# A change to a kernel

A Trainium2 kernel in raw Bass. Each change is traced through the code before it is run; then its result is given, and at the end why.

## The inputs

From the reference program:

~~~python
kernel_name = 'mk_adj_seq_d1_adj_512_87d4fe'
~~~

The reference program's inputs, by name, type and shape:

~~~text
x: float32 [8192, 512]
adj: int32 [8192, 8192]
L0_gnn_W: float32 [512, 64]
L0_gnn_a: float32 [128, 1]
L0_gnn_fc_w: float32 [512, 64]
L0_gnn_fc_b: float32 [512]
L0_gnn_ln1_g: float32 [512]
L0_gnn_ln1_b: float32 [512]
L0_gnn_ln2_g: float32 [512]
L0_gnn_ln2_b: float32 [512]
L0_gnn_fc1_w: float32 [1024, 512]
L0_gnn_fc1_b: float32 [1024]
L0_gnn_fc2_w: float32 [512, 1024]
L0_gnn_fc2_b: float32 [512]
~~~

## The kernel

This version passes the check below. Parts that the changes do not touch are left out, as marked.

~~~python
from contextlib import ExitStack
import numpy as np
import concourse.bass as bass
from concourse import mybir
ALU = mybir.AluOpType
ACT = mybir.ActivationFunctionType
AX_X = mybir.AxisListType.X
RMAX = bass.bass_isa.ReduceOp.max
F32 = mybir.dt.float32
F32R = mybir.dt.float32r
BF16 = mybir.dt.bfloat16
I32 = mybir.dt.int32
P = 128
N = 8192
D = 512
F = D // 8
HID = 2 * D
SLOPE = 0.2
EPS = 1e-5
KT = D // P
HT = HID // P
NT = N // P
BLK = 512
NB = N // BLK
TB = BLK // P
PAIR = 2
NQ = NT // PAIR
RA = 4
RM = 2
RX = 4
SUB = 256
NS = BLK // SUB
TS = SUB // P
GROUP_CHAIN = 2
EPI_CHAIN = 6
MLP_CHAIN = 2
FC1_AT = (0, 0, 1, 2, 4, 6, 7, 9)
GELU_AT = (0, 1, 3, 6, 6, 9, 10, 11)
SPLIT_AT = (2, 4, 4, 7, 10, 11, 12, 13)
FC2_AT = (3, 6, 7, 9, 11, 11, 13, 14)
FC_AT = (5, 8)
X2_AT = (6, 9)
XN_AT = (6, 12)
XT_AT = (9, 12)
HI_AT = (10, 14)
LO_AT = (11, 15)
Y_AT = 15
STORE_AT = 5
LOAD_AT = 6
BIAS_AT = 6
HALF = NQ // NS
BIAS_MM_AT = 5
FC1_PREP_AT = 7
STAGE2_AT = 15
FC2_PREP_AT = 16
ROWS_AT = 24
BIAS3_AT = 26
def gat_layer(nc, x, adj_tiles, w, a, fc_wt, fc_b, ln1_g, ln1_b, ln2_g, ln2_b,
              fc1_wt, fc1_b, fc2_wt, fc2_b, ident_in, out):
    ctx = ExitStack()
    with ctx:
        def sb(name, shape, dt):
            return ctx.enter_context(nc.sbuf_tensor(name, shape, dt))
        def bank(name):
            return ctx.enter_context(nc.psum_tensor(name, [P, 512], F32))
        def sem(name):
            return ctx.enter_context(nc.semaphore(name))
        def early(names, shape):
            with ExitStack() as own:
                return [own.enter_context(nc.sbuf_tensor(name, shape, F32))[:, :, :] for name in names]
        xin = early([f"xin{i}" for i in range(RX)], [P, TB, D])
        wpos = sb("wpos", [P, NT, 2 * F], F32R)
        wneg = sb("wneg", [P, NT, 2 * F], F32R)
        full = early(["full_pos", "full_neg"], [P, NT, F])
# ... lines 75 to 85 left out
        ident = sb("ident", [P, P], F32)
        ones = sb("ones", [P, P], F32)
        negd = sb("negd", [P, NT], F32)
        den_pos = sb("den_pos", [P, NT, 3], BF16)
        den_neg = sb("den_neg", [P, NT, 3], BF16)
        mean_wh = sb("mean_wh", [P, 1], F32)
# ... lines 92 to 98 left out
        KIB = 256
        arena = sb("arena", [P, 46 * KIB], F32)
        def part(start, kib):
            return arena[:, start * KIB:(start + kib) * KIB]
# ... lines 103 to 105 left out
        ht = part(16, 8).rearrange("p (k n) -> p k n", k=KT)
        wht = part(24, 2)
        wh_all = part(26, 16).rearrange("p (t f) -> p t f", t=NT)
        sact = part(16, 2)[0:NT, 0:3 * P].rearrange("p (c n) -> p c n", c=3)
        adj_ring = part(0, 16).bitcast(I32).rearrange("p (r n) -> p r n", r=RA)
        sign_ring = part(16, 4).bitcast(BF16).rearrange("p (r n) -> p r n", r=RM)
        s_bc = part(20, 4).rearrange("p (r n) -> p r n", r=2)
# ... lines 113 to 123 left out
        small = part(42, 4)
        wsb = small[:, 0:KT * F].rearrange("p (k f) -> p k f", k=KT)
        a2 = sb("a2", [F, 2], F32)
        g1 = sb("g1", [P, KT], F32)
        b1 = sb("b1", [P, KT], F32)
        g2 = sb("g2", [P, KT], F32)
        b2 = sb("b2", [P, KT], F32)
        fc1b = sb("fc1b", [P, HT], F32)
        small = small[:, KT * F:].rearrange("p (a n) -> p a n", n=NT)
        sd = small[:, 0:2, :]
        sac = small[:, 2:5, :]
        cols = small[:, 5:9, :]
        bd = small[:, 9:11, :]
        dmax = sb("dmax", [P, 2], F32)
        warm = sb("warm", [P, 2], F32)
        no_nb = sb("no_nb", [P, TB], F32)
        den1 = sb("den1", [P, TB], F32)
        rden = sb("rden", [P, TB], F32)
        sac_dram = nc.dram_tensor("sac_dram", (3, N), F32, kind="Internal").ap()
        banks = [bank(f"bank{i}") for i in range(8)]
        ps_t = banks[0:4]
        ps_wht = banks[4:6]
        ps_whj, ps_misc = banks[6:8]
        ps_sd = ps_whj[:, TB * F:]
        ps_pos, ps_neg, ps_den, ps_x = banks[0:4]
        ps_f = banks[4:6]
        ps_y = banks[6:8]
        consts_in = sem("consts_in")
# ... lines 152 to 155 left out
        hi_copied = sem("hi_copied")
        full_made = sem("full_made")
# ... lines 158 to 162 left out
        xin_in = [sem(f"xin_in{i}") for i in range(RX)]
        xin_free = sem("xin_free")
# ... lines 165 to 168 left out
        xt1 = sem("xt1")
        h1 = sem("h1")
        wht_ps = sem("wht_ps")
        wht_sb = sem("wht_sb")
        whj_ps = sem("whj_ps")
        whj_sb = sem("whj_sb")
        dmax_part = sem("dmax_part")
        dmax_all = sem("dmax_all")
        cols_set = sem("cols_set")
        exps_set = sem("exps_set")
        sact_ps = sem("sact_ps")
        sact_sb = sem("sact_sb")
        sac_out = sem("sac_out")
        mean_ps = sem("mean_ps")
        split_chain = sem("split_chain")
        phase1_done = sem("phase1_done")
        adj_in = [sem(f"adj_in{i}") for i in range(RA)]
        adj_free = sem("adj_free")
        s_in = [sem("s_in0"), sem("s_in1")]
        s_free = sem("s_free")
        ac_in = sem("ac_in")
        ac_free = sem("ac_free")
        sign_made = sem("sign_made")
        signed = sem("signed")
# ... lines 193 to 226 left out
        CONSTS = 10
        def has_store(ib, half):
            return not isinstance(ib, int) or 0 <= 2 * ib - 4 + half < 2 * NB - 2
# ... lines 230 to 236 left out
            emit(NB + 1, 1, False, ((True, False), (False, False)))
        @block.sync
        def _(sp):
            for dst, src in ((ident[:, :], ident_in),
                             (wsb, w.rearrange("(k p) n -> p k n", p=P)),
                             (a2[:, :], a),
                             (g1[:, :], ln1_g), (b1[:, :], ln1_b), (g2[:, :], ln2_g), (b2[:, :], ln2_b),
                             (fc1b[:, :], fc1_b),
                             (fcw2[0:F, :], fc_wt), (fcw2[F:P, :], fc_wt)):
                sp.dma_start(dst, src).then_inc(consts_in, 16)
            xg = x.rearrange("(g t p) n -> g p t n", t=TB, p=P)
            with sp.Fori(0, NB // RX) as gi:
                for par in range(RX):
                    g = gi * RX + par
                    sp.wait_ge(xin_free, g + 1)
                    sp.dma_start(xin[par], xg[bass.ds(g, 1)].rearrange("g p t n -> (g p) t n")
                                 ).then_inc(xin_in[par], 16)
            def load_adj(ib, q):
                sp.wait_ge(adj_free, ib * NQ + (q + 1))
                sp.dma_start(adj_ring[:, q % RA, :],
                             adj_tiles[bass.ds(ib, 1), q].rearrange("b p n -> (b p) n")
                             ).then_inc(adj_in[q % RA], 16)
            for q in range(RA):
                load_adj(0, q)
            sp.wait_ge(sact_sb, 3)
            for c in range(3):
                sp.dma_start(sac_dram[c].rearrange("(t p) -> t p", p=P), sact[:, c, :]).then_inc(sac_out, 16)
            sp.wait_ge(sac_out, 48)
            sp.dma_start(s_bc[:, 0, :], sac_dram[0:1, 0:BLK].broadcast_to([P, BLK])).then_inc(s_in[0], 16)
            xs = x.rearrange("(n t p) d -> n p t d", t=TS, p=P)
            os_ = out.rearrange("(n t p) d -> n p t d", t=TS, p=P)
            def block_sp(ib, par, attn, steps):
                first = isinstance(ib, int) and ib == 0
                for q in range(NQ):
                    half, c = divmod(q, HALF)
                    back, front = steps[half]
                    n = 2 * ib - 3 + half
                    if attn and not (first and q < RA):
                        load_adj(ib, q)
                    if first and q == RA:
                        sp.wait_ge(phase1_done, 1)
                        sp.dma_start(stage1, fc1_wt.rearrange("(k p) n -> p k n", p=P)).then_inc(stage1_in, 16)
                    if first and q == STAGE2_AT:
                        sp.wait_ge(stage1_read, 1)
                        sp.dma_start(stage2, fc2_wt.rearrange("(k p) n -> p k n", p=P)).then_inc(stage2_in, 16)
                    if first and q == ROWS_AT:
                        sp.wait_ge(stage2_read, 1)
                        sp.dma_start(fcb_bc, fc_b.broadcast_to([P, D])).then_inc(rows_in, 16)
                        sp.dma_start(xn[0:3, :], fc2_b.broadcast_to([3, D])).then_inc(rows_in, 16)
                    if attn and q == 3 * HALF // 4:
                        sp.wait_ge(ac_free, ib + 1)
                        for k, dst in ((1, a_bc), (2, c_bc)):
                            sp.dma_start(dst, sac_dram[k:k + 1, bass.ds(ib * BLK, BLK)]
                                         .broadcast_to([P, BLK])).then_inc(ac_in, 16)
                        sp.wait_ge(s_free, ib + 1)
                        nxt = (ib + 1) % NB
# ... lines 293 to 314 left out
        def _(pool):
            pool.memset(warm[:, :], 0.0).then_inc(consts_set, 1)
            pool.memset(ones[:, :], 1.0).then_inc(consts_set, 1)
            pool.memset(minus_half[:, :], -0.5).then_inc(consts_set, 1)
            pool.wait_ge(consts_set, 4)
            with pool.Fori(0, NB // 2) as gi:
                for par in range(2):
                    pool.wait_ge(var1, gi * 2 + (par + 1))
                    pool.tensor_tensor(rstd_2[:, par, :], var_eps[:, :], minus_half[:, :], ALU.pow
                                       ).then_inc(rstd1, 1)
            pool.wait_ge(dmax_part, 1)
            pool.partition_all_reduce(dmax[:, 1:2], dmax[:, 0:1], P, RMAX).then_inc(dmax_all, 1)
            pool.wait_ge(phase1_done, 1)
            def block_pool(ib, par, attn, steps):
                for half in range(NS):
                    back, front = steps[half]
                    n = 2 * ib - 3 + half
                    odd = half % 2
                    for c in range(HALF):
                        if front and c == BIAS_AT:
                            if isinstance(ib, int) and ib == 1:
                                pool.wait_ge(rows_in, 32)
                            pool.wait_ge(x_in[odd], ib * 16)
                            for t in range(TS):
                                pool.tensor_tensor(x2[odd][:, t, :], x2[odd][:, t, :], fcb_bc, ALU.add
                                                   ).then_inc(xb_made, 1)
                        for t in range(TS):
                            if front and c == X2_AT[t]:
                                pool.wait_ge(var2, n * TS + (TS + t + 1))
                                pool.tensor_tensor(rstd[:, t:t + 1], var_eps[:, t:t + 1],
                                                   minus_half[:, t:t + 1], ALU.pow).then_inc(rstd2, 1)
                        for h in range(HT):
                            if back and c == SPLIT_AT[h]:
                                pool.wait_ge(mhi_made, n * HT + (h + 1))
                                pool.tensor_tensor(m_lo[:, h % 2, :], gl[:, h % 2, :],
                                                   m_hi[:, h % 2, :].bitcast(F32), ALU.subtract
                                                   ).then_inc(m_made, 1)
            blocks(pool, block_pool)
        @block.scalar
        def _(act):
            act.sem_inc(masks, 2 * RM)
            act.sem_inc(whj_sb, 2)
            act.sem_inc(gelu_made, 2)
            act.wait_ge(consts_in, 16 * CONSTS)
            act.wait_ge(consts_set, 4)
            with act.Fori(0, NB // 2) as gi:
                for par in range(2):
                    g = gi * 2 + par
                    for k in range(KT):
                        act.wait_ge(xt1, g * KT + (k + 1))
                        act.activation(ht[:, k, :], ps_t[k][:, :], ACT.Identity, bias=b1[:, k:k + 1],
                                       scale=g1[:, k:k + 1]).then_inc(h1, 1)
                    act.wait_ge(wht_ps, g + 1)
                    act.wait_ge(whj_ps, g + 1)
                    act.copy(wht[0:F, :], ps_wht[par][0:F, :]).then_inc(wht_sb, 1)
                    act.wait_ge(whj_ps, g + 2)
                    act.copy(wh_all[:, bass.ds(g * TB, TB), :],
                             ps_whj[:, 0:TB * F].rearrange("p (t f) -> p t f", t=TB)).then_inc(whj_sb, 1)
                    act.copy(sd[:, :, bass.ds(g * TB, TB)],
                             ps_sd[:, 0:2 * TB].rearrange("p (t c) -> p c t", c=2)).then_inc(whj_sb, 1)
            act.wait_ge(cols_set, 4)
            act.activation(bd[:, 0, :], cols[:, 0, :], ACT.Exp).then_inc(exps_set, 1)
            act.activation(bd[:, 1, :], cols[:, 0, :], ACT.Exp, scale=SLOPE).then_inc(exps_set, 1)
            act.activation(sac[:, 1, :], cols[:, 2, :], ACT.Exp, scale=1 - SLOPE).then_inc(exps_set, 1)
            act.activation(sac[:, 2, :], cols[:, 3, :], ACT.Exp, scale=SLOPE - 1).then_inc(exps_set, 1)
            act.copy(sac[:, 0, :], sd[:, 0, :]).then_inc(exps_set, 1)
            act.wait_ge(full_made, 1)
            act.copy(wpos[:, :, 0:F], full[0]).then_inc(hi_copied, 1)
            act.wait_ge(sact_ps, 1)
            for c in range(3):
                act.copy(sact[:, c, :], ps_misc[0:NT, c * P:(c + 1) * P]).then_inc(sact_sb, 1)
            act.wait_ge(full_made, 2)
            act.copy(wneg[:, :, 0:F], full[1]).then_inc(hi_copied, 1)
            act.wait_ge(phase1_done, 1)
            def block_act(ib, par, attn, steps):
                act.activation(warm[:, 1:2], warm[:, 0:1], ACT.Gelu)
                for q in range(NQ):
                    half, c = divmod(q, HALF)
                    back, front = steps[half]
                    n = 2 * ib - 3 + half
                    if attn:
                        act.wait_ge(signed, ib * NQ + (q + 1))
                        act.wait_ge(masks_free, ib * NQ + (q + 1))
                        src = sign_ring[:, q % RM, :]
                        act.activation(mpos[:, q % RM, :], src, ACT.Relu, scale=2.0).then_inc(masks, 1)
                        act.activation(mneg[:, q % RM, :], src, ACT.Relu, scale=-2.0).then_inc(masks, 1)
                    for h in range(HT):
                        if back and c == GELU_AT[h]:
                            act.wait_ge(f_ps, n * HT + (h + 2))
                            act.wait_ge(m_made, n * HT + (h + 1))
                            act.activation(gl[:, h % 2, :], ps_f[h % 2][:, 0:SUB], ACT.Gelu,
                                           bias=fc1_bias[:, h:h + 1]).then_inc(gelu_made, 1)
                    for t in range(TS):
                        if front and c == HI_AT[t]:
                            act.wait_ge(xt2, n * TS + (TS + t + 2))
                            if t == 0:
                                act.wait_ge(f_ps, n * HT + (HT + 1))
                            act.copy(h2_hi[:, :, t * P:(t + 1) * P],
                                     ps_x[:, :].rearrange("p (k n) -> p k n", k=KT)).then_inc(h2hi_made, 1)
            blocks(act, block_act)
        @block.vector
        def _(dve):
            dve.memset(mean_wh[:, :], 0.0).then_inc(consts_set, 1)
            dve.sem_inc(xin_free, RX)
            dve.sem_inc(adj_free, RA)
            dve.sem_inc(ac_free, 1)
            dve.sem_inc(s_free, 1)
            dve.sem_inc(m_made, 2)
# ... lines 423 to 450 left out
            dve.wait_ge(whj_sb, 2 * NB + 2)
            dve.tensor_reduce(dmax[:, 0:1], sd[:, 1, :], AX_X, ALU.max).then_inc(dmax_part, 1)
            dve.tensor_scalar(negd[:, :], sd[:, 1, :], -1.0, None, ALU.mult).then_inc(split_chain, 1)
            dve.wait_ge(dmax_all, 1)
            dve.tensor_scalar(cols[:, 0, :], sd[:, 1, :], dmax[:, 1:2], None, ALU.subtract).then_inc(cols_set, 1)
            dve.tensor_scalar(cols[:, 1, :], sd[:, 0, :], dmax[:, 1:2], None, ALU.add).then_inc(cols_set, 1)
            dve.tensor_scalar(cols[:, 2, :], sd[:, 0, :], dmax[:, 1:2], 0.0, ALU.add, ALU.min).then_inc(cols_set, 1)
            dve.tensor_scalar(cols[:, 3, :], sd[:, 0, :], dmax[:, 1:2], 0.0, ALU.add, ALU.max).then_inc(cols_set, 1)
            dve.wait_ge(exps_set, 2)
            for c in range(2):
                dve.tensor_tensor(full[c], wh_all, bd[:, c, :].unsqueeze(2).broadcast_to([P, NT, F]), ALU.mult
                                  ).then_inc(full_made, 1)
            dve.wait_ge(exps_set, 5)
            step = 1
            for c, wdst, ddst in ((0, wpos, den_pos), (1, wneg, den_neg)):
                fac, rest = bd[:, c, :], cols[:, c, :]
                dve.tensor_copy(ddst[:, :, 0], fac).then_inc(split_chain, 1)
                step += 1
                dve.wait_ge(split_chain, step)
                dve.tensor_tensor(rest, fac, ddst[:, :, 0], ALU.subtract).then_inc(split_chain, 1)
                step += 1
                dve.wait_ge(split_chain, step)
                dve.tensor_copy(ddst[:, :, 1], rest).then_inc(split_chain, 1)
                step += 1
                dve.wait_ge(split_chain, step)
                dve.tensor_tensor(ddst[:, :, 2], rest, ddst[:, :, 1], ALU.subtract).then_inc(split_chain, 1)
                dve.wait_ge(hi_copied, c + 1)
                dve.tensor_tensor(wdst[:, :, F:2 * F], full[c], wdst[:, :, 0:F].bitcast(F32), ALU.subtract
                                  ).then_inc(split_chain, 1)
                step += 2
            dve.wait_ge(mean_ps, 1)
            dve.tensor_scalar(mean_wh[0:F, :], ps_wht[0][0:F, 0:1], 1.0 / N, None, ALU.mult).then_inc(split_chain, 1)
            dve.memset(ps_den[:, :], 0.0).then_inc(split_chain, 1)
            dve.wait_ge(split_chain, step + 2)
            dve.wait_ge(sac_out, 48)
            dve.sem_inc(phase1_done, 1)
            def prepare(q):
                if q == FC1_PREP_AT:
                    dve.wait_ge(bias_mm, 1)
                    dve.tensor_tensor(fc1_bias[:, :], ps_y[0][:, 0:HT], fc1b[:, :], ALU.add).then_inc(prep_chain, 1)
                    for k in range(KT):
                        dve.tensor_scalar(stage1[:, k, :], stage1[:, k, :], g2[:, k:k + 1], None, ALU.mult
                                          ).then_inc(prep_chain, 1)
                if q == FC1_PREP_AT + 2:
                    dve.wait_ge(prep_chain, 5)
                    dve.tensor_copy(fc1_hi[:, :, :], stage1).then_inc(prep_chain, 1)
                if q == FC1_PREP_AT + 4:
                    dve.wait_ge(prep_chain, 6)
                    dve.tensor_tensor(fc1_lo[:, :, :], stage1, fc1_hi[:, :, :].bitcast(F32), ALU.subtract
                                      ).then_inc(stage1_read, 1)
                if q == FC2_PREP_AT:
                    dve.wait_ge(stage2_in, 16)
                    dve.tensor_copy(fc2_hi[:, :, :], stage2).then_inc(prep_chain, 1)
                if q == FC2_PREP_AT + 2:
                    dve.wait_ge(prep_chain, 7)
                    dve.tensor_tensor(fc2_lo[:, :, :], stage2, fc2_hi[:, :, :].bitcast(F32), ALU.subtract
                                      ).then_inc(stage2_read, 1)
                if q == BIAS3_AT:
                    dve.wait_ge(rows_in, 32)
                    dve.memset(ones3, 1.0).then_inc(bias_chain, 1)
                    for p3 in range(3):
                        dve.tensor_copy(tail3, xn[0:3, :]).then_inc(bias_chain, 1)
                        dve.wait_ge(bias_chain, 1 + 3 * p3 + 1)
                        if p3 == 0:
                            dve.tensor_scalar(bias3[0:3, :], tail3, ident[0:3, 0:1], None, ALU.mult
                                              ).then_inc(bias_chain, 1)
                        else:
                            dve.scalar_tensor_tensor(out=bias3[0:3, :], in0=tail3, scalar=ident[0:3, p3:p3 + 1],
                                                     in1=bias3[0:3, :], op0=ALU.mult, op1=ALU.add
                                                     ).then_inc(bias_chain, 1)
                        dve.tensor_tensor(xn[0:3, :], xn[0:3, :], tail3, ALU.subtract).then_inc(bias_chain, 1)
                        dve.wait_ge(bias_chain, 1 + 3 * p3 + 3)
                    dve.sem_inc(bias3_made, 1)
            def s_loads(ib, par):
                if isinstance(ib, int):
                    return (ib // 2 + 1) * 16
                return (ib - par) * 8 + 16
            def sign(ib, par, q):
                dve.wait_ge(masks, ib * (2 * NQ) + (2 * q + 2))
                for u in range(PAIR):
                    j = PAIR * q + u
                    ins = dve.tensor_scalar(sign_ring[:, q % RM, u * BLK:(u + 1) * BLK], s_bc[:, par, :],
                                            negd[:, j:j + 1], 0.5, ALU.is_ge, ALU.subtract)
                ins.then_inc(sign_made, 1)
                if q == NQ - 1:
                    dve.wait_ge(sign_made, ib * NQ + NQ)
                    dve.sem_inc(s_free, 1)
            def mask_sign(ib, q):
# ... lines 539 to 541 left out
                dve.scalar_tensor_tensor(out=sign_ring[:, q % RM, :], in0=adj_ring[:, q % RA, :], scalar=0.0,
                                         in1=sign_ring[:, q % RM, :], op0=ALU.is_gt, op1=ALU.mult
                                         ).then_inc(signed, 1)
                dve.wait_ge(signed, k + 1)
                dve.sem_inc(adj_free, 1)
            def epilogue(ib, q):
                e = ib * EPI_CHAIN
                if q == 0:
                    dve.wait_ge(attn_ps, ib + 1)
                    dve.wait_ge(ac_in, ib * 32 + 32)
                    dve.wait_ge(comb_free, ib + 1)
                    dve.tensor_tensor(comb, a_bc, ps_pos[:, :], ALU.mult).then_inc(epi_chain, 1)
                    dve.tensor_tensor(tmp, c_bc, ps_neg[:, :], ALU.mult).then_inc(epi_chain, 1)
                    dve.wait_ge(epi_chain, e + 1)
                    h = P // 2
                    dve.tensor_tensor(a_bc[0:h, :], a_bc[0:h, :], ps_den[0:h, :], ALU.mult).then_inc(den_parts, 1)
                    dve.tensor_tensor(a_bc[h:P, :], c_bc[h:P, :], ps_den[h:P, :], ALU.mult).then_inc(den_parts, 1)
                if q == 1:
                    dve.wait_ge(den_parts, ib * 2 + 2)
                    dve.sem_inc(attn_ps_free, 1)
                    dve.wait_ge(epi_chain, e + 2)
                    dve.tensor_tensor(comb, comb, tmp, ALU.add).then_inc(epi_chain, 1)
                if q == 3:
                    dve.wait_ge(den_col, ib + 1)
                    dve.tensor_scalar(no_nb[:, :], ps_x[:, 0:TB], 0.0, None, ALU.is_equal).then_inc(epi_chain, 1)
                    dve.wait_ge(epi_chain, e + 4)
                    dve.tensor_tensor(den1[:, :], no_nb[:, :], ps_x[:, 0:TB], ALU.add).then_inc(epi_chain, 1)
                    dve.wait_ge(epi_chain, e + 5)
                    dve.sem_inc(den_col_read, 1)
                    dve.reciprocal(rden[:, :], den1[:, :]).then_inc(epi_chain, 1)
                if q == 5:
                    dve.wait_ge(den_sum, ib + 1)
                    dve.tensor_scalar(c_bc, ps_x[:, :], 0.0, None, ALU.is_equal).then_inc(den_read, 1)
                    dve.wait_ge(den_read, ib + 1)
                    dve.wait_ge(epi_chain, e + 6)
                    dve.scalar_tensor_tensor(out=comb, in0=c_bc, scalar=mean_wh[:, 0:1], in1=comb,
                                             op0=ALU.mult, op1=ALU.add).then_inc(comb_made, 1)
                    dve.wait_ge(comb_made, ib + 1)
                    dve.sem_inc(ac_free, 1)
# ... lines 581 to 604 left out
            def gelu_high(n, h):
                dve.wait_ge(gelu_made, n * HT + (h + 3))
                dve.wait_ge(m_free, n * HT + (h + 1))
                dve.tensor_copy(m_hi[:, h % 2, :], gl[:, h % 2, :]).then_inc(mhi_made, 1)
# ... lines 609 to 613 left out
            def block_dve(ib, par, attn, steps):
# ... lines 615 to 617 left out
                for q in range(NQ):
# ... lines 619 to 623 left out
                        if q + 1 < NQ:
                            sign(ib, par, q + 1)
                    if isinstance(ib, int) and ib == 0:
                        prepare(q)
                    if steps[0][1]:
                        epilogue(ib - 1, q)
                    for h in range(HT):
# ... lines 631 to 643 left out
        def _(pe):
# ... lines 645 to 652 left out
            def transpose_group(g, par, k):
                if k == 0:
                    pe.wait_ge(xn1, g + 1)
                for t in range(TB):
                    ins = pe.transpose(ps_t[k][:, t * P:(t + 1) * P], xin[par][:, t, k * P:(k + 1) * P],
                                       ident[:, :])
                ins.then_inc(xt1, 1)
                if k == KT - 1:
                    pe.wait_ge(xt1, g * KT + KT)
                    pe.sem_inc(xin_free, 1)
            def project(g, par, nxt):
                pe.wait_ge(wht_sb, g + 1)
                for k in range(KT):
                    pe.wait_ge(h1, g * KT + (k + 1))
                    ins = pe.matmul(ps_wht[par % 2][0:F, :], wsb[:, k, :], ht[:, k, :],
                                    start=(k == 0), stop=(k == KT - 1))
                    if k == KT - 1:
                        ins.then_inc(wht_ps, 1)
                    if nxt:
                        transpose_group(g + 1, (par + 1) % RX, k)
                pe.wait_ge(wht_sb, g + 3)
                pe.wait_ge(whj_sb, g * 2 + 2)
                for t in range(TB):
                    pe.matmul(ps_sd[:, 2 * t:2 * t + 2], wht[0:F, t * P:(t + 1) * P], a2[:, :],
                              start=True, stop=True)
                    ins = pe.transpose(ps_whj[:, t * F:(t + 1) * F], wht[0:F, t * P:(t + 1) * P],
                                       ident[0:F, 0:F])
                ins.then_inc(whj_ps, 1)
            for k in range(KT):
                transpose_group(0, 0, k)
            with pe.Fori(0, NB // RX - 1) as gi:
                for par in range(RX):
                    project(gi * RX + par, par, True)
            for par in range(RX):
                project(NB - RX + par, par, par < RX - 1)
            pe.wait_ge(exps_set, 5)
            for c in range(3):
                ins = pe.transpose(ps_misc[0:NT, c * P:(c + 1) * P], sac[:, c, :], ident[:, :])
            ins.then_inc(sact_ps, 1)
            pe.wait_ge(consts_set, 4)
            for t in range(NT):
                ins = pe.matmul(ps_wht[0][0:F, 0:1], wh_all[:, t, :], ones[:, 0:1], start=(t == 0), stop=(t == NT - 1))
            ins.then_inc(mean_ps, 1)
            def attention(ib, q):
                pe.wait_ge(masks, ib * (2 * NQ) + (2 * q + 6))
                if q == 0:
                    pe.wait_ge(attn_ps_free, ib + 1)
                r = q % RM
                for u in range(PAIR):
                    j = PAIR * q + u
                    cut = slice(u * BLK, (u + 1) * BLK)
                    pe.matmul(ps_pos[:, :], wpos[:, j, :], mpos[:, r, cut], start=(j == 0), stop=(j == NT - 1))
                    pe.matmul(ps_neg[:, :], wneg[:, j, :], mneg[:, r, cut], start=(j == 0), stop=(j == NT - 1))
                for c, (m, dw) in enumerate(((mpos, den_pos), (mneg, den_neg))):
                    for u in range(PAIR):
                        j = PAIR * q + u
                        o = 32 * (2 * c + u)
                        half = m[:, r, u * BLK:(u + 1) * BLK].bitcast(BF16)[:, 1::2]
                        ins = pe.matmul(ps_den[o:o + 3, :], dw[:, j, :], half, start=(q == 0), stop=(q == NQ - 1),
                                        tile_position=(0, o))
                ins.then_inc(masks_free, 1)
                if q == NQ - 1:
                    pe.wait_ge(masks_free, ib * NQ + (NQ + RM))
                    pe.sem_inc(attn_ps, 1)
# ... lines 717 to 769 left out
                if h == HT - 1:
                    pe.wait_ge(m_free, n * HT + (HT + 2))
                    pe.sem_inc(y_ps, 1)
            pe.wait_ge(phase1_done, 1)
            def block_pe(ib, par, attn, steps):
                for q in range(NQ):
                    half, c = divmod(q, HALF)
                    back, front = steps[half]
                    n = 2 * ib - 3 + half
                    for h in range(HT):
                        if back and c == FC2_AT[h]:
                            fc2(ib, n, h)
                        if back and c == FC1_AT[h]:
                            fc1(n, h)
                    if isinstance(ib, int) and ib == 0 and q == BIAS_MM_AT:
                        pe.wait_ge(stage1_in, 16)
                        for h in range(HT):
                            for k in range(KT):
                                ins = pe.matmul(ps_y[0][:, h:h + 1], stage1[:, k, h * P:(h + 1) * P],
                                                b2[:, k:k + 1], start=(k == 0), stop=(k == KT - 1))
                        ins.then_inc(bias_mm, 1)
                    if steps[0][1]:
                        denominators(ib - 1, q)
                    for t in range(TS):
                        if front and c == XT_AT[t]:
                            transpose_rows(n + 1, t)
                        if front and c == FC_AT[t]:
                            fc(ib - 1, n + 1, half, t)
                    if attn:
                        attention(ib, q)
            blocks(pe, block_pe)
def kernel(**inputs):
# ... lines 802 to 806 left out
    def columns(v):
        return v.reshape(-1, P).T
# ... lines 809 to 818 left out
    aps = {k: nc.dram_tensor("in_" + k, v.shape, mybir.dt.from_np(v.dtype), kind="ExternalInput").ap()
           for k, v in arrays.items()}
    out = nc.dram_tensor("out", (N, D), F32, kind="ExternalOutput").ap()
# ... lines 822 to 825 left out
~~~

## The check

Each version is built for the chip and then run in the instruction-level simulator with its race detector on. The run must end, and the outputs must be finite and agree with the reference within bounds. A version can fail by a data race, a semaphore race, a deadlock, NaN or inf, wrong values, a read of memory that it has not written, or a refusal by the build. The simulator fills memory that was never written with NaN and refuses most reads of bytes that still belong to an earlier tile.

## Change 1, to the kernel above

~~~diff
--- before.py
+++ after.py
@@ -5,7 +5,6 @@
 ALU = mybir.AluOpType
 ACT = mybir.ActivationFunctionType
 AX_X = mybir.AxisListType.X
-RMAX = bass.bass_isa.ReduceOp.max
 F32 = mybir.dt.float32
 F32R = mybir.dt.float32r
 BF16 = mybir.dt.bfloat16
@@ -49,12 +48,15 @@
 LOAD_AT = 6
 BIAS_AT = 6
 HALF = NQ // NS
-BIAS_MM_AT = 5
-FC1_PREP_AT = 7
-STAGE2_AT = 15
-FC2_PREP_AT = 16
-ROWS_AT = 24
-BIAS3_AT = 26
+WT = NT // 4
+WEIGHTS_AT = (0, 1, 3, 5)
+STAGE1_AT = 10
+BIAS_MM_AT = 11
+FC1_PREP_AT = 12
+STAGE2_AT = 20
+FC2_PREP_AT = 21
+ROWS_AT = 27
+BIAS3_AT = 29
 def gat_layer(nc, x, adj_tiles, w, a, fc_wt, fc_b, ln1_g, ln1_b, ln2_g, ln2_b,
               fc1_wt, fc1_b, fc2_wt, fc2_b, ident_in, out):
     ctx = ExitStack()
@@ -106,7 +108,7 @@
         ht = part(16, 8).rearrange("p (k n) -> p k n", k=KT)
         wht = part(24, 2)
         wh_all = part(26, 16).rearrange("p (t f) -> p t f", t=NT)
-        sact = part(16, 2)[0:NT, 0:3 * P].rearrange("p (c n) -> p c n", c=3)
+        sact = part(24, 2)[0:NT, 0:3 * P].rearrange("p (c n) -> p c n", c=3)
         adj_ring = part(0, 16).bitcast(I32).rearrange("p (r n) -> p r n", r=RA)
         sign_ring = part(16, 4).bitcast(BF16).rearrange("p (r n) -> p r n", r=RM)
         s_bc = part(20, 4).rearrange("p (r n) -> p r n", r=2)
@@ -131,10 +133,10 @@
         fc1b = sb("fc1b", [P, HT], F32)
         small = small[:, KT * F:].rearrange("p (a n) -> p a n", n=NT)
         sd = small[:, 0:2, :]
-        sac = small[:, 2:5, :]
+        ac = small[:, 2:4, :]
         cols = small[:, 5:9, :]
         bd = small[:, 9:11, :]
-        dmax = sb("dmax", [P, 2], F32)
+        dmax = sb("dmax", [P, 3], F32)
         warm = sb("warm", [P, 2], F32)
         no_nb = sb("no_nb", [P, TB], F32)
         den1 = sb("den1", [P, TB], F32)
@@ -145,6 +147,7 @@
         ps_wht = banks[4:6]
         ps_whj, ps_misc = banks[6:8]
         ps_sd = ps_whj[:, TB * F:]
+        ps_dt, ps_dmax, _, ps_s = ps_t
         ps_pos, ps_neg, ps_den, ps_x = banks[0:4]
         ps_f = banks[4:6]
         ps_y = banks[6:8]
@@ -173,17 +176,21 @@
         whj_ps = sem("whj_ps")
         whj_sb = sem("whj_sb")
         dmax_part = sem("dmax_part")
+        dmax_row = sem("dmax_row")
+        dmax_one = sem("dmax_one")
+        dmax_ps = sem("dmax_ps")
         dmax_all = sem("dmax_all")
         cols_set = sem("cols_set")
         exps_set = sem("exps_set")
-        sact_ps = sem("sact_ps")
+        s_ps = sem("s_ps")
+        ac_ps = sem("ac_ps")
         sact_sb = sem("sact_sb")
         sac_out = sem("sac_out")
         mean_ps = sem("mean_ps")
         split_chain = sem("split_chain")
-        phase1_done = sem("phase1_done")
+        low_made = sem("low_made")
+        weights_made = sem("weights_made")
         adj_in = [sem(f"adj_in{i}") for i in range(RA)]
-        adj_free = sem("adj_free")
         s_in = [sem("s_in0"), sem("s_in1")]
         s_free = sem("s_free")
         ac_in = sem("ac_in")
@@ -237,6 +244,8 @@
             emit(NB + 1, 1, False, ((True, False), (False, False)))
         @block.sync
         def _(sp):
+            xg = x.rearrange("(g t p) n -> g p t n", t=TB, p=P)
+            sp.dma_start(xin[0], xg[0]).then_inc(xin_in[0], 16)
             for dst, src in ((ident[:, :], ident_in),
                              (wsb, w.rearrange("(k p) n -> p k n", p=P)),
                              (a2[:, :], a),
@@ -244,25 +253,28 @@
                              (fc1b[:, :], fc1_b),
                              (fcw2[0:F, :], fc_wt), (fcw2[F:P, :], fc_wt)):
                 sp.dma_start(dst, src).then_inc(consts_in, 16)
-            xg = x.rearrange("(g t p) n -> g p t n", t=TB, p=P)
-            with sp.Fori(0, NB // RX) as gi:
+            for g in range(1, RX):
+                sp.dma_start(xin[g], xg[g]).then_inc(xin_in[g], 16)
+            with sp.Fori(1, NB // RX) as gi:
                 for par in range(RX):
                     g = gi * RX + par
-                    sp.wait_ge(xin_free, g + 1)
+                    sp.wait_ge(xin_free, g + (1 - RX))
                     sp.dma_start(xin[par], xg[bass.ds(g, 1)].rearrange("g p t n -> (g p) t n")
                                  ).then_inc(xin_in[par], 16)
             def load_adj(ib, q):
-                sp.wait_ge(adj_free, ib * NQ + (q + 1))
+                sp.wait_ge(signed, ib * NQ + (q + 1))
                 sp.dma_start(adj_ring[:, q % RA, :],
                              adj_tiles[bass.ds(ib, 1), q].rearrange("b p n -> (b p) n")
                              ).then_inc(adj_in[q % RA], 16)
             for q in range(RA):
                 load_adj(0, q)
+            sp.wait_ge(sact_sb, 1)
+            sp.dma_start(sac_dram[0].rearrange("(t p) -> t p", p=P), sact[:, 0, :]).then_inc(sac_out, 16)
+            sp.wait_ge(sac_out, 16)
+            sp.dma_start(s_bc[:, 0, :], sac_dram[0:1, 0:BLK].broadcast_to([P, BLK])).then_inc(s_in[0], 16)
             sp.wait_ge(sact_sb, 3)
-            for c in range(3):
+            for c in range(1, 3):
                 sp.dma_start(sac_dram[c].rearrange("(t p) -> t p", p=P), sact[:, c, :]).then_inc(sac_out, 16)
-            sp.wait_ge(sac_out, 48)
-            sp.dma_start(s_bc[:, 0, :], sac_dram[0:1, 0:BLK].broadcast_to([P, BLK])).then_inc(s_in[0], 16)
             xs = x.rearrange("(n t p) d -> n p t d", t=TS, p=P)
             os_ = out.rearrange("(n t p) d -> n p t d", t=TS, p=P)
             def block_sp(ib, par, attn, steps):
@@ -273,8 +285,9 @@
                     n = 2 * ib - 3 + half
                     if attn and not (first and q < RA):
                         load_adj(ib, q)
-                    if first and q == RA:
-                        sp.wait_ge(phase1_done, 1)
+                    if first and q == STAGE1_AT:
+                        sp.wait_ge(weights_made, NT // WT)
+                        sp.wait_ge(mean_ps, 1)
                         sp.dma_start(stage1, fc1_wt.rearrange("(k p) n -> p k n", p=P)).then_inc(stage1_in, 16)
                     if first and q == STAGE2_AT:
                         sp.wait_ge(stage1_read, 1)
@@ -284,6 +297,8 @@
                         sp.dma_start(fcb_bc, fc_b.broadcast_to([P, D])).then_inc(rows_in, 16)
                         sp.dma_start(xn[0:3, :], fc2_b.broadcast_to([3, D])).then_inc(rows_in, 16)
                     if attn and q == 3 * HALF // 4:
+                        if first:
+                            sp.wait_ge(sac_out, 48)
                         sp.wait_ge(ac_free, ib + 1)
                         for k, dst in ((1, a_bc), (2, c_bc)):
                             sp.dma_start(dst, sac_dram[k:k + 1, bass.ds(ib * BLK, BLK)]
@@ -322,9 +337,14 @@
                     pool.wait_ge(var1, gi * 2 + (par + 1))
                     pool.tensor_tensor(rstd_2[:, par, :], var_eps[:, :], minus_half[:, :], ALU.pow
                                        ).then_inc(rstd1, 1)
-            pool.wait_ge(dmax_part, 1)
-            pool.partition_all_reduce(dmax[:, 1:2], dmax[:, 0:1], P, RMAX).then_inc(dmax_all, 1)
-            pool.wait_ge(phase1_done, 1)
+            pool.wait_ge(whj_sb, 2 * NB + 2)
+            pool.wait_ge(exps_set, 2)
+            for p in range(NT // WT):
+                for c in range(2):
+                    tiles = slice(p * WT, (p + 1) * WT)
+                    pool.tensor_tensor(full[c][:, tiles, :], wh_all[:, tiles, :],
+                                       bd[:, c, tiles].unsqueeze(2).broadcast_to([P, WT, F]), ALU.mult
+                                       ).then_inc(full_made, 1)
             def block_pool(ib, par, attn, steps):
                 for half in range(NS):
                     back, front = steps[half]
@@ -357,43 +377,52 @@
             act.sem_inc(gelu_made, 2)
             act.wait_ge(consts_in, 16 * CONSTS)
             act.wait_ge(consts_set, 4)
-            with act.Fori(0, NB // 2) as gi:
+            def nodes_first(g):
+                act.wait_ge(whj_ps, g + 2)
+                act.copy(wh_all[:, bass.ds(g * TB, TB), :],
+                         ps_whj[:, 0:TB * F].rearrange("p (t f) -> p t f", t=TB)).then_inc(whj_sb, 1)
+                act.copy(sd[:, :, bass.ds(g * TB, TB)],
+                         ps_sd[:, 0:2 * TB].rearrange("p (t c) -> p c t", c=2)).then_inc(whj_sb, 1)
+            def project_act(g, par):
+                for k in range(KT):
+                    act.wait_ge(xt1, g * KT + (k + 1))
+                    act.activation(ht[:, k, :], ps_t[k][:, :], ACT.Identity, bias=b1[:, k:k + 1],
+                                   scale=g1[:, k:k + 1]).then_inc(h1, 1)
+                    if k == 2 and not (isinstance(g, int) and g == 0):
+                        nodes_first(g - 1)
+                act.wait_ge(wht_ps, g + 1)
+                act.copy(wht[0:F, :], ps_wht[par][0:F, :]).then_inc(wht_sb, 1)
+            for g in range(2):
+                project_act(g, g)
+            with act.Fori(1, NB // 2) as gi:
                 for par in range(2):
-                    g = gi * 2 + par
-                    for k in range(KT):
-                        act.wait_ge(xt1, g * KT + (k + 1))
-                        act.activation(ht[:, k, :], ps_t[k][:, :], ACT.Identity, bias=b1[:, k:k + 1],
-                                       scale=g1[:, k:k + 1]).then_inc(h1, 1)
-                    act.wait_ge(wht_ps, g + 1)
-                    act.wait_ge(whj_ps, g + 1)
-                    act.copy(wht[0:F, :], ps_wht[par][0:F, :]).then_inc(wht_sb, 1)
-                    act.wait_ge(whj_ps, g + 2)
-                    act.copy(wh_all[:, bass.ds(g * TB, TB), :],
-                             ps_whj[:, 0:TB * F].rearrange("p (t f) -> p t f", t=TB)).then_inc(whj_sb, 1)
-                    act.copy(sd[:, :, bass.ds(g * TB, TB)],
-                             ps_sd[:, 0:2 * TB].rearrange("p (t c) -> p c t", c=2)).then_inc(whj_sb, 1)
-            act.wait_ge(cols_set, 4)
+                    project_act(gi * 2 + par, par)
+            nodes_first(NB - 1)
+            act.wait_ge(s_ps, 1)
+            act.copy(sact[:, 0, :], ps_s[0:NT, 0:P]).then_inc(sact_sb, 1)
+            act.wait_ge(cols_set, 3)
             act.activation(bd[:, 0, :], cols[:, 0, :], ACT.Exp).then_inc(exps_set, 1)
             act.activation(bd[:, 1, :], cols[:, 0, :], ACT.Exp, scale=SLOPE).then_inc(exps_set, 1)
-            act.activation(sac[:, 1, :], cols[:, 2, :], ACT.Exp, scale=1 - SLOPE).then_inc(exps_set, 1)
-            act.activation(sac[:, 2, :], cols[:, 3, :], ACT.Exp, scale=SLOPE - 1).then_inc(exps_set, 1)
-            act.copy(sac[:, 0, :], sd[:, 0, :]).then_inc(exps_set, 1)
-            act.wait_ge(full_made, 1)
-            act.copy(wpos[:, :, 0:F], full[0]).then_inc(hi_copied, 1)
-            act.wait_ge(sact_ps, 1)
-            for c in range(3):
-                act.copy(sact[:, c, :], ps_misc[0:NT, c * P:(c + 1) * P]).then_inc(sact_sb, 1)
-            act.wait_ge(full_made, 2)
-            act.copy(wneg[:, :, 0:F], full[1]).then_inc(hi_copied, 1)
-            act.wait_ge(phase1_done, 1)
+            act.activation(ac[:, 0, :], cols[:, 1, :], ACT.Exp, scale=1 - SLOPE).then_inc(exps_set, 1)
+            act.activation(ac[:, 1, :], cols[:, 2, :], ACT.Exp, scale=SLOPE - 1).then_inc(exps_set, 1)
+            act.wait_ge(ac_ps, 1)
+            for c in range(2):
+                act.copy(sact[:, 1 + c, :], ps_misc[0:NT, c * P:(c + 1) * P]).then_inc(sact_sb, 1)
+            def high_weights(p):
+                tiles = slice(p * WT, (p + 1) * WT)
+                for c, wdst in enumerate((wpos, wneg)):
+                    act.wait_ge(full_made, 2 * p + c + 1)
+                    act.copy(wdst[:, tiles, 0:F], full[c][:, tiles, :]).then_inc(hi_copied, 1)
             def block_act(ib, par, attn, steps):
                 act.activation(warm[:, 1:2], warm[:, 0:1], ACT.Gelu)
                 for q in range(NQ):
                     half, c = divmod(q, HALF)
                     back, front = steps[half]
                     n = 2 * ib - 3 + half
+                    if isinstance(ib, int) and ib == 0 and q in WEIGHTS_AT:
+                        high_weights(WEIGHTS_AT.index(q))
                     if attn:
-                        act.wait_ge(signed, ib * NQ + (q + 1))
+                        act.wait_ge(signed, ib * NQ + (q + (RA + 1)))
                         act.wait_ge(masks_free, ib * NQ + (q + 1))
                         src = sign_ring[:, q % RM, :]
                         act.activation(mpos[:, q % RM, :], src, ACT.Relu, scale=2.0).then_inc(masks, 1)
@@ -415,8 +444,7 @@
         @block.vector
         def _(dve):
             dve.memset(mean_wh[:, :], 0.0).then_inc(consts_set, 1)
-            dve.sem_inc(xin_free, RX)
-            dve.sem_inc(adj_free, RA)
+            dve.sem_inc(signed, RA)
             dve.sem_inc(ac_free, 1)
             dve.sem_inc(s_free, 1)
             dve.sem_inc(m_made, 2)
@@ -451,39 +479,42 @@
             dve.wait_ge(whj_sb, 2 * NB + 2)
             dve.tensor_reduce(dmax[:, 0:1], sd[:, 1, :], AX_X, ALU.max).then_inc(dmax_part, 1)
             dve.tensor_scalar(negd[:, :], sd[:, 1, :], -1.0, None, ALU.mult).then_inc(split_chain, 1)
+            dve.memset(ps_den[:, :], 0.0).then_inc(split_chain, 1)
+            dve.wait_ge(dmax_row, 1)
+            dve.tensor_reduce(dmax[0:1, 1:2], ps_dt[0:1, 0:P], AX_X, ALU.max).then_inc(dmax_one, 1)
+            dve.wait_ge(dmax_ps, 1)
+            dve.tensor_copy(dmax[:, 2:3], ps_dmax[:, 0:1]).then_inc(dmax_all, 1)
             dve.wait_ge(dmax_all, 1)
-            dve.tensor_scalar(cols[:, 0, :], sd[:, 1, :], dmax[:, 1:2], None, ALU.subtract).then_inc(cols_set, 1)
-            dve.tensor_scalar(cols[:, 1, :], sd[:, 0, :], dmax[:, 1:2], None, ALU.add).then_inc(cols_set, 1)
-            dve.tensor_scalar(cols[:, 2, :], sd[:, 0, :], dmax[:, 1:2], 0.0, ALU.add, ALU.min).then_inc(cols_set, 1)
-            dve.tensor_scalar(cols[:, 3, :], sd[:, 0, :], dmax[:, 1:2], 0.0, ALU.add, ALU.max).then_inc(cols_set, 1)
-            dve.wait_ge(exps_set, 2)
-            for c in range(2):
-                dve.tensor_tensor(full[c], wh_all, bd[:, c, :].unsqueeze(2).broadcast_to([P, NT, F]), ALU.mult
-                                  ).then_inc(full_made, 1)
-            dve.wait_ge(exps_set, 5)
-            step = 1
-            for c, wdst, ddst in ((0, wpos, den_pos), (1, wneg, den_neg)):
-                fac, rest = bd[:, c, :], cols[:, c, :]
-                dve.tensor_copy(ddst[:, :, 0], fac).then_inc(split_chain, 1)
-                step += 1
+            dve.tensor_scalar(cols[:, 0, :], sd[:, 1, :], dmax[:, 2:3], None, ALU.subtract).then_inc(cols_set, 1)
+            dve.tensor_scalar(cols[:, 1, :], sd[:, 0, :], dmax[:, 2:3], 0.0, ALU.add, ALU.min).then_inc(cols_set, 1)
+            dve.tensor_scalar(cols[:, 2, :], sd[:, 0, :], dmax[:, 2:3], 0.0, ALU.add, ALU.max).then_inc(cols_set, 1)
+            dve.wait_ge(exps_set, 4)
+            step = 2
+            for i in range(3):
+                for c, ddst in enumerate((den_pos, den_neg)):
+                    src = bd[:, c, :] if i == 0 else cols[:, c, :]
+                    dve.tensor_copy(ddst[:, :, i], src).then_inc(split_chain, 1)
+                step += 2
                 dve.wait_ge(split_chain, step)
-                dve.tensor_tensor(rest, fac, ddst[:, :, 0], ALU.subtract).then_inc(split_chain, 1)
-                step += 1
-                dve.wait_ge(split_chain, step)
-                dve.tensor_copy(ddst[:, :, 1], rest).then_inc(split_chain, 1)
-                step += 1
-                dve.wait_ge(split_chain, step)
-                dve.tensor_tensor(ddst[:, :, 2], rest, ddst[:, :, 1], ALU.subtract).then_inc(split_chain, 1)
-                dve.wait_ge(hi_copied, c + 1)
-                dve.tensor_tensor(wdst[:, :, F:2 * F], full[c], wdst[:, :, 0:F].bitcast(F32), ALU.subtract
-                                  ).then_inc(split_chain, 1)
-                step += 2
-            dve.wait_ge(mean_ps, 1)
-            dve.tensor_scalar(mean_wh[0:F, :], ps_wht[0][0:F, 0:1], 1.0 / N, None, ALU.mult).then_inc(split_chain, 1)
-            dve.memset(ps_den[:, :], 0.0).then_inc(split_chain, 1)
-            dve.wait_ge(split_chain, step + 2)
-            dve.wait_ge(sac_out, 48)
-            dve.sem_inc(phase1_done, 1)
+                if i < 2:
+                    for c, ddst in enumerate((den_pos, den_neg)):
+                        src = bd[:, c, :] if i == 0 else cols[:, c, :]
+                        dve.tensor_tensor(cols[:, c, :], src, ddst[:, :, i], ALU.subtract).then_inc(split_chain, 1)
+                    step += 2
+                    dve.wait_ge(split_chain, step)
+            def low_weights(p):
+                tiles = slice(p * WT, (p + 1) * WT)
+                for c, wdst in enumerate((wpos, wneg)):
+                    dve.wait_ge(hi_copied, 2 * p + c + 1)
+                    dve.tensor_tensor(wdst[:, tiles, F:2 * F], full[c][:, tiles, :],
+                                      wdst[:, tiles, 0:F].bitcast(F32), ALU.subtract).then_inc(low_made, 1)
+                dve.wait_ge(low_made, 2 * p + 2)
+                dve.sem_inc(weights_made, 1)
+                if p == NT // WT - 1:
+                    dve.wait_ge(mean_ps, 1)
+                    dve.tensor_scalar(mean_wh[0:F, :], ps_wht[0][0:F, 0:1], 1.0 / N, None, ALU.mult
+                                      ).then_inc(split_chain, 1)
+                    dve.wait_ge(split_chain, step + 1)
             def prepare(q):
                 if q == FC1_PREP_AT:
                     dve.wait_ge(bias_mm, 1)
@@ -542,8 +573,6 @@
                 dve.scalar_tensor_tensor(out=sign_ring[:, q % RM, :], in0=adj_ring[:, q % RA, :], scalar=0.0,
                                          in1=sign_ring[:, q % RM, :], op0=ALU.is_gt, op1=ALU.mult
                                          ).then_inc(signed, 1)
-                dve.wait_ge(signed, k + 1)
-                dve.sem_inc(adj_free, 1)
             def epilogue(ib, q):
                 e = ib * EPI_CHAIN
                 if q == 0:
@@ -624,6 +653,8 @@
                         if q + 1 < NQ:
                             sign(ib, par, q + 1)
                     if isinstance(ib, int) and ib == 0:
+                        if q in WEIGHTS_AT:
+                            low_weights(WEIGHTS_AT.index(q))
                         prepare(q)
                     if steps[0][1]:
                         epilogue(ib - 1, q)
@@ -660,16 +691,7 @@
                 if k == KT - 1:
                     pe.wait_ge(xt1, g * KT + KT)
                     pe.sem_inc(xin_free, 1)
-            def project(g, par, nxt):
-                pe.wait_ge(wht_sb, g + 1)
-                for k in range(KT):
-                    pe.wait_ge(h1, g * KT + (k + 1))
-                    ins = pe.matmul(ps_wht[par % 2][0:F, :], wsb[:, k, :], ht[:, k, :],
-                                    start=(k == 0), stop=(k == KT - 1))
-                    if k == KT - 1:
-                        ins.then_inc(wht_ps, 1)
-                    if nxt:
-                        transpose_group(g + 1, (par + 1) % RX, k)
+            def nodes_first(g):
                 pe.wait_ge(wht_sb, g + 3)
                 pe.wait_ge(whj_sb, g * 2 + 2)
                 for t in range(TB):
@@ -678,23 +700,46 @@
                     ins = pe.transpose(ps_whj[:, t * F:(t + 1) * F], wht[0:F, t * P:(t + 1) * P],
                                        ident[0:F, 0:F])
                 ins.then_inc(whj_ps, 1)
+            def project(g, par):
+                pe.wait_ge(wht_sb, g + 1)
+                for k in range(KT):
+                    pe.wait_ge(h1, g * KT + (k + 1))
+                    ins = pe.matmul(ps_wht[par % 2][0:F, :], wsb[:, k, :], ht[:, k, :],
+                                    start=(k == 0), stop=(k == KT - 1))
+                    if k == KT - 1:
+                        ins.then_inc(wht_ps, 1)
+                    if not (isinstance(g, int) and g == NB - 1):
+                        transpose_group(g + 1, (par + 1) % RX, k)
+                    if k == 1 and not (isinstance(g, int) and g == 0):
+                        nodes_first(g - 1)
             for k in range(KT):
                 transpose_group(0, 0, k)
-            with pe.Fori(0, NB // RX - 1) as gi:
+            for g in range(RX):
+                project(g, g)
+            with pe.Fori(1, NB // RX - 1) as gi:
                 for par in range(RX):
-                    project(gi * RX + par, par, True)
-            for par in range(RX):
-                project(NB - RX + par, par, par < RX - 1)
-            pe.wait_ge(exps_set, 5)
-            for c in range(3):
-                ins = pe.transpose(ps_misc[0:NT, c * P:(c + 1) * P], sac[:, c, :], ident[:, :])
-            ins.then_inc(sact_ps, 1)
+                    project(gi * RX + par, par)
+            for g in range(NB - RX, NB):
+                project(g, g % RX)
+            nodes_first(NB - 1)
+            pe.wait_ge(whj_sb, 2 * NB + 2)
+            pe.transpose(ps_s[0:NT, 0:P], sd[:, 0, :], ident[:, :]).then_inc(s_ps, 1)
+            pe.wait_ge(dmax_part, 1)
+            pe.transpose(ps_dt[0:1, 0:P], dmax[:, 0:1], ident[:, :]).then_inc(dmax_row, 1)
             pe.wait_ge(consts_set, 4)
+            pe.wait_ge(dmax_one, 1)
+            pe.matmul(ps_dmax[:, 0:1], ones[0:1, :], dmax[0:1, 1:2], start=True, stop=True).then_inc(dmax_ps, 1)
             for t in range(NT):
                 ins = pe.matmul(ps_wht[0][0:F, 0:1], wh_all[:, t, :], ones[:, 0:1], start=(t == 0), stop=(t == NT - 1))
             ins.then_inc(mean_ps, 1)
+            pe.wait_ge(exps_set, 4)
+            for c in range(2):
+                ins = pe.transpose(ps_misc[0:NT, c * P:(c + 1) * P], ac[:, c, :], ident[:, :])
+            ins.then_inc(ac_ps, 1)
             def attention(ib, q):
                 pe.wait_ge(masks, ib * (2 * NQ) + (2 * q + 6))
+                if isinstance(ib, int) and ib == 0 and q % (WT // PAIR) == 0:
+                    pe.wait_ge(weights_made, q // (WT // PAIR) + 1)
                 if q == 0:
                     pe.wait_ge(attn_ps_free, ib + 1)
                 r = q % RM
@@ -770,7 +815,6 @@
                 if h == HT - 1:
                     pe.wait_ge(m_free, n * HT + (HT + 2))
                     pe.sem_inc(y_ps, 1)
-            pe.wait_ge(phase1_done, 1)
             def block_pe(ib, par, attn, steps):
                 for q in range(NQ):
                     half, c = divmod(q, HALF)
~~~

### Trace

1. Hunks in order.
 - RMAX goes. WT=16 and WEIGHTS_AT=(0,1,3,5) are new, and the block-0 prepare steps move later (stage1 at 10, bias matmul 11, prep 12, stage2 20, prep 21, rows 27, bias3 29).
 - `sact` moves from part(16,2) to part(24,2). `sac` becomes `ac` (planes 2:4), and `dmax` gets 3 columns. Banks 0, 1 and 3 are named ps_dt, ps_dmax and ps_s.
 - Semaphores added: dmax_row, dmax_one, dmax_ps, s_ps, ac_ps, low_made, weights_made. Removed: sact_ps, phase1_done, adj_free.
 - sync: the first four x loads have no wait, `load_adj` waits `signed`, sac_dram is stored in two parts, and the stage1 DMA waits weights_made and mean_ps.
 - pool: makes `full` in 4 parts; the all-reduce is gone.
 - scalar: wh_all/sd copies are delayed into the next group; high weights are written inside block 0.
 - vector: `signed` starts at RA; new dmax path, new split order, `low_weights` in block 0; the wait and adj_free increment in mask_sign go.
 - tensor: `nodes_first` is delayed; dmax transpose and broadcast matmul; attention waits weights_made.

2. x loads. Groups 0..3 go to four untouched buffers. Group 4 waits `xin_free >= g + (1 - RX)` = 1, given after group 0's transposes; group 15 waits 12, given after group 11. The removed initial RX matches the subtracted RX.

3. Projection, group 0 on PE. Both `wht_sb` waits (g+1 and g+3) stay, and a copy of group g must give g+3, so the start is 2. For g=1, at k==1, `nodes_first(0)` waits wht_sb>=3 (copy 0) and whj_sb>=2 (initial 2). Scalar, at k==2 of group 1, waits whj_ps>=2. PE reaches that increment once h1>=6, which scalar gave at k=1. No cycle.

4. Does dropping `act.wait_ge(whj_ps, g + 1)` before overwriting `wht` open a race? Within project_act(g), `nodes_first(g - 1)` already waited for whj_ps >= (g-1)+2 = g+1. The same value is met earlier in the queue.

5. Middle and last groups. PE's Fori(1,3) gives g=4..11, then 12..15 as ints; g=15 skips the next transposes. For g=8, nodes_first(7) waits whj_sb>=16, which is 2+2*7, after scalar's copies of group 6. `ht[k]` is rewritten for g+1 only after xt1 of a transpose issued behind matmul k of g; the Trainium skill on TensorE states that matmuls complete in program order. After the loops `nodes_first(15)` gives whj_sb=34 = 2*NB+2.

6. Banks after projection. PE waits whj_sb>=34, so scalar's reads of banks 0..6 are done. ps_s is bank 3, ps_dt bank 0, ps_dmax bank 1, the mean is in bank 4. Vector's memset of bank 2 follows its own wait for 34. Scalar reads bank 3 while vector reads bank 0: different banks, so the collision rule in the skill's PSUM page is not touched.

7. The dmax path. dmax[:,0:1] is [128,1]; its transpose is [1,128] in bank 0. The reduce writes dmax[0:1,1:2] and raises dmax_one. The matmul has K=1, M=128, N=1 with `ones[0:1, :]`, after consts_set>=4. The copy to column 2 is followed by `dve.wait_ge(dmax_all, 1)` before its use as a pointer scalar. Every byte has a writer, and the operands are legal fp32 SBUF into PSUM.

8. cols and exps. cols_set now reaches 3 and scalar waits 3. exps_set reaches 4; pool waits 2 (both bd planes), vector 4, PE 4. The split overwrites cols 0 and 1 only after exps_set>=4, when scalar has read them. split_chain is 2 at the start (negd, memset), then 4, 6, 8, 10, 12; the mean makes 13 = step+1. The three bf16 pieces have the old values.

9. sact over wht. Both are part(24,2). Scalar's first sact write follows s_ps, behind PE's last reads of wht. sact no longer lies under sign_ring, so the removed sac_out wait on vector protected nothing there. sac_out: 16 before the s_bc read, when only one DMA counts on it, and 48 before a_bc/c_bc at q=12. s_bc and sign_ring lie over ht; the s_bc load stands behind sact_sb, s_ps and all projection matmuls.

10. Weights in block 0. Pool gives full_made 1..8 in order p, c. Scalar waits 2p+c+1, vector waits hi_copied 2p+c+1, then low_made 2p+2, then raises weights_made. Attention q uses tiles 2q and 2q+1: q=8 starts at tile 16 and waits 2; q=24 waits 4. The wpos bytes lie over xin, whose last readers come before whj_sb=34.

11. Deadlock? Vector at q=1 needs masks>=6 for sign(2): scalar's masks(0) come after high_weights(0) and signed>=5. At q=5 vector needs hi_copied 8; scalar gets there after masks(4), needing masks_free 5, which is attention(2) with weights_made>=1. All exist. mean_ps is raised by PE before the blocks. No cycle there.

12. adj ring. load_adj(0,4) waits signed>=5 = RA+1, so mask_sign(0), the only reader of slot 0, has completed. Scalar's offset is RA+1, matching. The removed wait in mask_sign guarded just the manual increment. sign(q+2) still waits for the masks that read its slot.

13. Stage order. stage1 at q=10 waits weights_made 4 and mean_ps, covering pool, scalar and PE reads of full and wh_all. SP reaches it after signed>=11, mask_sign(6). PE's bias matmuls at 11 and vector's prep at 12 follow; stage1_read comes at 16, stage2 at 20, stage2_read at 23, rows at 27, bias3 at 29. load_adj(0,27) needs only mask 23. prep_chain counts stay 5, 6, 7.

14. Does stage1 at q=10..16 overlap a_bc/c_bc, loaded at q=12? Previously a_bc/c_bc were loaded at 12 with no wait for stage1_read, so an overlap would have left an unordered pair in the passing kernel. Whether stage1 touches sact at 24..26, or mpos lies under `full` while full is live until q=5, depends on declarations left out (75-85, 103-105). Parts of block_dve, block_sp, blocks and mask_sign are also unseen. Printed lines show no clash.

15. Weighing. Counts, banks and orders close everywhere they are printed. The riskiest new access is reading `full` and writing wpos during block 0; `pe.wait_ge(weights_made, q // (WT // PAIR) + 1)` and SP's weights_made wait close it. The forecast is a pass, with hidden overlays as the residual risk.

Verdict before the run: it passes the check (chance of passing: 86 in 100).

### Result

The version passed the check.

## Why change 1 passed

A near version failed with a data race:

~~~text
RaceCondition: Single-core race (core 0)
WRITE(xin0) without proper synchronization with prior op READ(xin0) which is DVE instruction #2, but this WRITE is only synchronized with DVE instructions through #0. The current op is SDMA packets on HWDGE queue of SP (qSPDynamicHW) engines 0,1,2,3,4,5,6,7,8,9,10,11,12,13,14,15 (#14 on engine 0).
Prior Instruction I-2490 : DVE BNStats wait:S[xin_in0]>=R[DVE_tmp_2487] out=[dt.float32@stats_2_set:[[48, 128], [1, 6]]] in=[dt.float32@xin0_set:[[2048, 128], [1, 512]]] 
[cut]
~~~

From that version to this one:

~~~diff
--- before.py
+++ after.py
@@ -6,5 +6,4 @@
 ACT = mybir.ActivationFunctionType
 AX_X = mybir.AxisListType.X
-RMAX = bass.bass_isa.ReduceOp.max
 F32 = mybir.dt.float32
 F32R = mybir.dt.float32r
@@ -446,5 +445,4 @@
         def _(dve):
             dve.memset(mean_wh[:, :], 0.0).then_inc(consts_set, 1)
-            dve.sem_inc(xin_free, RX)
             dve.sem_inc(signed, RA)
             dve.sem_inc(ac_free, 1)
~~~

The new SP loop starts at group 4 and waits `sp.wait_ge(xin_free, g + (1 - RX))`. With RX=4 the thresholds run from 1 for g=4 to 12 for g=15. The count must therefore start at 0, so the wait holds a load into `xin[g % RX]` until group g-4 has been transposed. PE raises `xin_free` after `xt1` reaches `g * KT + KT`, and its transposes stand behind `pe.wait_ge(xn1, g + 1)`.

The change drops `dve.sem_inc(xin_free, RX)` along with the old threshold `g + 1`. Groups 0 to 3 now load with no wait, into buffers nothing has used.

The near version kept that increment. Its count starts at 4, so the waits for g=4 to 7, needing 1 to 4, can all be met before any group is transposed. Its message shows a SP DMA doing `WRITE(xin0)` unordered with `READ(xin0)` by a DVE BNStats. By the thresholds this is likely group 4's load over group 0's statistics; the group number is not printed. The rule, from the code and the message: the initial credit and the wait's offset must change together. The passing kernel before the change had RX credits with threshold `g + 1`, so group 4 needed 5.

The trace in hindsight. The forecast was right. Step 2 decided it: group 4 waits 1, group 15 waits 12, and "The removed initial RX matches the subtracted RX". The near run confirms that this pairing matters. 

Step 14 argued from the earlier pass that stage1 does not overlap `a_bc`/`c_bc`, and left open whether stage1 touches `sact` and whether `mpos` lies under `full`, since those declarations are omitted. The pass settles that doubt for the simulator, not for a chip. The order of `block_dve` used in step 11 leans on omitted lines.

To carry over. When a buffer ring's first loads are taken out of the waiting loop, recompute the free-semaphore threshold together with its initial increment, and check that the first reuse of each slot needs a real release by the last reader.
